# A change to a kernel

A Trainium2 kernel in Tile. Each change is traced through the code before it is run; then its result is given, and at the end why.

## The inputs

The reference program's inputs, by name, type and shape:

~~~text
L0_attn_x: float32 [8, 256, 128]
L0_attn_Wq: float32 [1024, 128]
L0_attn_Wk: float32 [1024, 128]
L0_attn_Wv: float32 [2048, 128]
L0_attn_Wb: float32 [16, 128]
L0_attn_Wa: float32 [16, 128]
L0_attn_A_log: float32 [16]
L0_attn_dt_bias: float32 [16]
L0_attn_Wo: float32 [128, 2048]
L0_attn_conv_q: float32 [1024, 4]
L0_attn_conv_k: float32 [1024, 4]
L0_attn_conv_v: float32 [2048, 4]
L0_ffn_weight: float32 [128, 128]
L1_attn_wq: float32 [128, 128]
L1_attn_wk: float32 [32, 128]
L1_attn_wv: float32 [32, 128]
L1_attn_wo: float32 [128, 128]
L1_ffn_Wr: float32 [8, 128]
L1_ffn_Wg: float32 [8, 512, 128]
L1_ffn_Wu: float32 [8, 512, 128]
L1_ffn_Wd: float32 [8, 128, 512]
~~~

## The kernel

This version passes the check below. Parts that the changes do not touch are left out, as marked.

~~~python
from contextlib import ExitStack
from typing import NamedTuple
import numpy as np
import concourse.bass as bass
import concourse.tile as tile
from concourse import mybir
from concourse._compat import with_exitstack
F32 = mybir.dt.float32
I32 = mybir.dt.int32
AF = mybir.ActivationFunctionType
ALU = mybir.AluOpType
AX = mybir.AxisListType
PSUM = bass.MemoryType.PSUM
DRAM = bass.MemoryType.DRAM
P = 128
B, T, D = 8, 256, 128
NT = B * T // P
H, DK, DV, KW = 16, 64, 128, 4
C = 64
NC = T // C
NPR = H // 2
HP = NPR // 2
NH = NPR // HP
S32 = 32
NKV, GS, HD = 4, 4, 8
E, DFF = 8, 512
NF = DFF // P
TS = T // P
LISTS = (8, 8)
XS = 8
# ... lines 31 to 37 left out
    same = row // C == col // C
# ... lines 39 to 76 left out
class Unit(NamedTuple):
    engine: str
    us: float
    needs: tuple = ()
    take: tuple = ()
    give: tuple = ()
    sets: tuple = ()
    late: float = 0.12
def merge(streams, slots):
    slots = {tag: [0.0] * n for tag, n in slots.items()}
    free, happened = {}, {}
    heads = [[0.0, next(s), s] for s in streams]
    while heads:
        able = []
        for k, (t, u, _) in enumerate(heads):
            short = any(len(slots[x]) < u.take.count(x) for x in u.take)
            if not short and all(e in happened for e in u.needs):
                ready = [happened[e] for e in u.needs] + [min(slots[x]) for x in u.take]
                able.append((max([t, free.get(u.engine, 0.0)] + ready), k))
        first = min(able)[0]
        at, k = min((x for x in able if x[0] <= first + SLACK), key=lambda x: x[1])
        u, stream = heads[k][1:]
        free[u.engine] = at + u.us
        done = at + u.us + u.late
        for x in u.take:
            slots[x].remove(min(slots[x]))
        for x in u.give:
            slots[x].append(done)
        for e in u.sets:
            happened[e] = done
        following = next(stream, None)
        if following is None:
# ... lines 109 to 115 stand in the diff
    mm = nc.tensor.matmul
    cp = ctx.enter_context(tc.tile_pool(name="const", bufs=1))
    x_in = a["x"].rearrange("(n p) d -> p n d", p=P)
    x_out = out.rearrange("(n p) d -> p n d", p=P)
    dram = ctx.enter_context(tc.tile_pool(name="dram", bufs=1, space=DRAM))
    x1 = dram.tile([P, NT, D], F32, name="x1")
    xTd = dram.tile([P, NT * P], F32, name="xTd")
    cst = cp.tile([P, N_CONST, P], F32, name="cst")
    nc.scalar.dma_start(cst, a["cst"])
    wab = cp.tile([P, 2, 2 * NPR], F32, name="wab")
    nc.scalar.dma_start(wab, a["wab"].rearrange("d p g i -> d p (g i)"))
    gate = cp.tile([P, 2, NPR], F32, name="gate")
    for j, name in enumerate(("A_log", "dt_bias")):
        for par in range(2):
            nc.scalar.dma_start(gate[C * par : C * par + C, j, :], a[name][par].partition_broadcast(C))
# ... lines 131 to 135 left out
    le64 = const(C_LE64)[:, :C]
# ... lines 137 to 142 left out
    def over_cols(v, n=P):
        return v.unsqueeze(2).to_broadcast([P, v.shape[1], n])
# ... lines 145 to 157 left out
    wp = gx.enter_context(tc.tile_pool(name="g_w", bufs=1))
# ... lines 159 to 164 left out
    pend = wp.tile(shape, F32, name="pend")
    wo = wp.tile([P, H, D], F32, name="wo")
    with tc.tile_pool(name="g_ln", bufs=2) as lp, tc.tile_pool(name="g_lp", bufs=4, space=PSUM) as pp:
        x = lp.tile([P, NT, D], F32, name="x", bufs=1)
        xT = lp.tile([P, NT * P], F32, name="xT", bufs=1)
# ... lines 170 to 172 left out
        for q in range(4):
            cols = slice(512 * q, 512 * (q + 1))
            xn = lp.tile([P, 4, D], F32, tag="ln_xn", name=f"xna{q}")
            layernorm(x[:, 4 * q : 4 * q + 4, :], xn, lp, f"a{q}")
            ps = pp.tile([P, 4, P], F32, tag="ps", name=f"lnpsa{q}")
# ... lines 178 to 181 left out
        ps = pp.tile([P, NBC, 2 * NPR], F32, tag="ps", name="gateps")
        for t in range(NBC):
            for par in range(2):
                rows = slice(C * par, C * par + C)
                mm(ps[rows, t, :], xT[:, t * C : (t + 1) * C], wab[:, par, :], start=True, stop=True)
        z = lp.tile(shape, F32, tag="rla", name="gate_z")
        e = lp.tile(shape, F32, tag="dm", name="gate_e")
        u = lp.tile(shape, F32, tag="rla", name="gate_u")
        r = lp.tile(shape, F32, tag="dm", name="gate_r")
# ... lines 191 to 198 left out
        nc.vector.scalar_tensor_tensor(e, z, -1.0, z, ALU.mult, ALU.min)
        nc.scalar.activation(e, e, AF.Exp)
        nc.scalar.activation(negA, gate[:, 0, :], AF.Exp)
        nc.vector.tensor_scalar(negA, negA, -1.0, None, ALU.mult)
        nc.vector.tensor_scalar(u, e, 1.0, None, ALU.add)
        nc.vector.scalar_tensor_tensor(e, u, -1.0, e, ALU.add, ALU.subtract)
        nc.vector.reciprocal(r, u)
        nc.vector.tensor_tensor(e, e, r, ALU.mult)
        nc.scalar.activation(u, u, AF.Ln)
        nc.vector.tensor_tensor(u, u, e, ALU.subtract)
        nc.vector.scalar_tensor_tensor(u, z, 0.0, u, ALU.max, ALU.add)
        nc.vector.tensor_tensor(la, u, over_chunks(negA), ALU.mult)
        for lhsT, dst, name in ((le, pin, "pin"), (gt, dec, "dec"), (cross, pend, "pend")):
            ps = pp.tile(shape, F32, tag="ps", name=f"{name}ps")
            mm(ps, lhsT, la, start=True, stop=True)
            nc.scalar.activation(dst, ps, AF.Exp)
    with (
        gx,
        tc.tile_pool(name="g_s", bufs=2) as sp,
        tc.tile_pool(name="g_b", bufs=2) as bp,
# ... lines 219 to 227 stand in the diff
            nc.gpsimd.memset(m, 0.0)
        def rsqrt(dst, src, tag):
            t = bp.tile(list(src.shape), F32, tag="rsq", name=f"rsq{tag}")
            bits = dst.bitcast(I32)
            nc.vector.tensor_scalar(bits, src.bitcast(I32), 1, None, ALU.logical_shift_right)
            nc.vector.tensor_scalar(bits, bits, -1.0, float(0x5F3759DF), ALU.mult, ALU.add)
            for _ in range(3):
                nc.vector.tensor_tensor(t, dst, dst, ALU.mult)
                nc.vector.scalar_tensor_tensor(t, t, -0.5, src, ALU.mult, ALU.mult)
                nc.vector.scalar_tensor_tensor(dst, t, 1.5, dst, ALU.add, ALU.mult)
# ... lines 238 to 243 left out
            )
        def rows(h):
            return slice(C * h, C * h + C)
        def chan(h):
            return rows(1 - h)
        def quad(h, k):
            return slice(C * h + S32 * k, C * h + S32 * k + S32)
# ... lines 251 to 258 stand in the diff
        small = [P, NC, NPR]
        def loads():
            for b, q in enumerate(seqs):
                yield Unit("SP", 0.5, take=("xT",), sets=(("xT", b),), late=2.5)
                q.xT = bp.tile([P, T], F32, tag="xT", name=f"xT{b}")
                nc.sync.dma_start(q.xT, xTd[:, b * T : (b + 1) * T])
        def weights(v):
            kind = "wv" if v else "w"
# ... lines 267 to 273 stand in the diff
            yield Unit("PE", 0.95, needs=needs + (("xT", b),), take=("pa", ytag) + take, give=(wtag,) + give, sets=sets, late=0.35)
            xT = seqs[b].xT
            ps = pa.tile([P, 2, T], F32, tag="pa", name=f"proj{y[1:]}")
            y = sp.tile([P, 2, T], F32, tag=ytag, name=y, bufs=4 if ytag == "y" else 2)
            for j in range(2):
                mm(ps[:, j, :], w()[:, j, :], xT, start=True, stop=True)
# ... lines 280 to 282 left out
            for j, i in enumerate((i0, i1)):
                yield Unit("DVE", 1.17, give=("pa",) if j else ())
                for s in range(1, KW):
                    nc.vector.scalar_tensor_tensor(
                        y[:, j, s:], ps[:, j, : T - s], conv[:, i, KW - 1 - s : KW - s], y[:, j, s:], ALU.mult, ALU.add
                    )
            yield Unit("ACT", 0.53, give=() if ytag == "y" else (ytag,), sets=(("silu", y.name),))
# ... lines 290 to 295 left out
            return y
        def channels(jobs):
            while jobs:
                b, n, i = jobs.pop(0)
                q = seqs[b]
                k = HP * n + i
# ... lines 302 to 308 stand in the diff
                )
                yield Unit("ACT", 0.53, sets=(("sq", b, k),))
                nc.scalar.activation(y, q.kq[n][:, i], AF.Square)
                q.sq[k] = y
        def norms():
            for b, q in enumerate(seqs):
                for n in range(NH):
                    yield Unit(
# ... lines 317 to 323 stand in the diff
                    ps = pb.tile([P, 2 * T], F32, tag="ps", name=f"nr{b}_{n}")
                    for i in range(HP):
                        sums = q.sq[HP * n + i].rearrange("p s t -> p (s t)")
                        mm(ps[S32 * i : S32 * i + S32, :], heads, sums, start=True, stop=True)
                    yield Unit("ACT", 0.47, give=("pb",))
                    nr = sp.tile([P, 2, T], F32, tag="nr", name=f"nr{b}_{n}", bufs=1)
                    nc.scalar.copy(nr.rearrange("p s t -> p (s t)"), ps)
                    yield Unit("PE", 1.0, take=("pb",), late=0.3)
                    nps = pb.tile([P, 2, NC, HP], F32, tag="ps", name=f"nps{b}_{n}")
                    for s in range(2):
                        for c in range(NC):
                            for h in range(2):
                                cols = slice(c * C, (c + 1) * C)
# ... lines 337 to 358 stand in the diff
        def values(jobs):
            while jobs:
                b, i = jobs.pop(0)
                q = seqs[b]
                n = i // HP
                tile_ = {}
                def dst():
# ... lines 366 to 372 stand in the diff
                    2 * NPR + 2 * i,
                    2 * NPR + 2 * i + 1,
                    dst,
                    f"yv{b}_{i}",
                    (("rn", b), ("wv", b, i)) + (() if first else (("vt", b, n),)),
                    take,
                    "yv",
                    "wv",
                    ("xT",) if i == NPR - 1 else (),
                    (("vt", b, n),) if first else (),
                )
                yield Unit("PE", 0.42, take=("pb",), late=0.3)
# ... lines 385 to 394 stand in the diff
                    tag = f"{b}_{c}"
                    yield Unit("POOL", 1.0, take=("rla",))
                    rla = gp.tile([P, NPR, C], F32, tag="rla", name=f"rla{tag}", bufs=1)
                    nc.gpsimd.tensor_tensor(
                        rla,
                        le64.unsqueeze(1).to_broadcast([P, NPR, C]),
                        over_cols(la[:, b * NC + c, :], C),
                        ALU.mult,
                    )
                    yield Unit("PE", 1.08, take=("pb", "dm"), give=() if c else ("rla",), late=0.2)
                    ps = pb.tile([P, NPR, C], F32, tag="ps", name=f"G{tag}")
                    mm(ps, gt, rla, start=True, stop=True)
                    if c > 0:
                        yield Unit("PE", 1.06, take=("pb", "pbs"), give=("rla",), late=0.2)
                        ps2 = pb.tile([P, NPR, C], F32, tag="ps", name=f"pb{tag}")
                        mm(ps2, cross, rla, start=True, stop=True)
                    yield Unit("ACT", 1.2, give=("pb",))
                    q.dm[c] = gp.tile([P, NPR, C], F32, tag="dm", name=f"dm{tag}")
                    nc.scalar.activation(q.dm[c], ps, AF.Exp)
                    if c > 0:
# ... lines 415 to 444 stand in the diff
                    for n in range(NH):
                        give = ("pbs",) if n == NH - 1 else ()
                        yield Unit(
                            "POOL", 0.69, needs=(("kk", b, c, n), ("pbs", b, c)), give=give, sets=(("qs", b, c, n),)
                        )
                        cols = slice(c * C, (c + 1) * C)
                        x = q.kq[n][:, :, 1, cols]
                        nc.gpsimd.tensor_tensor(x, x, q.pbs[c][:, n * HP : (n + 1) * HP], ALU.mult)
        def inverses():
            for b, q in enumerate(seqs):
                yield Unit("PE", 0.22, needs=(("nbh", b),), take=("pb",), late=0.3)
                ps = pb.tile([NC * NPR, P], F32, tag="ps", name=f"nbT{b}")
                nc.tensor.transpose(ps, q.nbh.rearrange("p n c i -> p (n c i)"), ident)
                yield Unit("DVE", 0.25, give=("pb",))
                nbT = gp.tile([NC * NPR, P], F32, tag="nbT", name=f"nbT{b}", bufs=1)
                nc.vector.tensor_copy(nbT, ps)
                yield Unit("SP", 2.5, late=0.1)
                nbd = gp.tile([P, S32], F32, tag="nbd", name=f"nbd{b}", bufs=1)
                for k in range(4):
                    ks = slice(S32 * k, S32 * k + S32)
                    nc.sync.dma_start(nbd[ks], nbT[:, ks])
                yield Unit("SP", 0.8, take=("md",))
                md = gp.tile([P, S32, S32], F32, tag="md", name=f"md{b}", bufs=1)
# ... lines 468 to 477 left out
                nb = gp.tile([P, S32, S32], F32, tag="nb", name=f"nb{b}", bufs=1)
# ... lines 479 to 482 left out
                for s in range(S32 - 1):
                    n, m = s + 1, S32 - 1 - s
                    last = s == S32 - 2
                    yield Unit("POOL", 2 * (0.23 + 0.0019 * n * m), give=("nb",) if last else (), late=0.05)
                    to = tmp[:, : n * m].rearrange("p (j t) -> p j t", t=m)
                    nc.gpsimd.tensor_tensor(
                        to,
                        md[:, :n, s : s + 1].to_broadcast([P, n, m]),
                        nb[:, s : s + 1, s + 1 :].to_broadcast([P, n, m]),
                        ALU.mult,
                    )
                    nc.gpsimd.tensor_tensor(md[:, :n, s + 1 :], md[:, :n, s + 1 :], to, ALU.add)
                yield Unit("SP", 0.5, give=("md",), late=2.5)
                inv = dp.tile([4, NC * NPR, S32, S32], F32, tag="inv", name=f"inv{b}")
                nc.sync.dma_start(inv.rearrange("k b j t -> (k b) j t"), md)
                yield Unit("SP", 2.4, take=("mt",), sets=(("mt", b),), late=2.8)
                q.mt = mts[b % 2]
                for k in range(4):
                    js = slice(S32 * (k % 2), S32 * (k % 2) + S32)
                    nc.sync.dma_start(
                        q.mt[S32 * k : S32 * k + S32, :, :, :, js].rearrange("j n c i t -> j (n c i) t"),
                        inv[k].rearrange("b j t -> j b t"),
# ... lines 505 to 539 stand in the diff
        steps = [(c, n) for c in range(NC) for n in range(NH)]
        def pairs(ps, ro, lhsT, rhs, start=True, stop=True):
            one = start and stop
            return [
                (ps[ro(h), i], lhsT(i, h), rhs(i, h), start and (one or i == 0), stop and (one or i == HP - 1))
                for i in range(HP)
                for h in range(2)
            ]
# ... lines 548 to 558 left out
        def by_tokens(b, s, ps):
            c, n = steps[s]
            cols = slice(c * C, (c + 1) * C)
            kq = seqs[b].kq[n]
            return pairs(ps, rows, lambda i, h: kq[chan(h), i, 0, cols], lambda i, h: ident[chan(h), chan(h)])
        def taking(s):
            c = steps[s][0]
            return (("kb",) if c > 0 else ()) + (("kd",) if c + 1 < NC else ())
        def take_tokens(b, s, ps):
            q = seqs[b]
# ... lines 569 to 575 stand in the diff
                ins = nc.vector.tensor_tensor(q.kd[s], ps, over_cols(dec[:, b * NC + c, hs], C), ALU.mult)
            return ins
# ... lines 578 to 588 stand in the diff
                    if n != which:
                        continue
# ... lines 591 to 597 stand in the diff
                    if c == 0:
# ... lines 599 to 614 stand in the diff
                                ky[:, 0], chan, lambda i, h: q.kb[s + 1][rows(h), i], lambda i, h: q.mt[rows(h), n1, c1, i]
                            )
# ... lines 617 to 637 stand in the diff
                            take=taking(s + 2),
                            give=done,
                            sets=() if against else (("ky", b, s),),
# ... lines 641 to 705 stand in the diff
                    nc.scalar.activation(sq, o, AF.Square)
                    yield Unit(
                        "DVE", 0.6, give=("osq",) + (("mt",) if s + 1 == len(steps) else ()), sets=(("ss", b, c, n),)
                    )
                    nc.vector.tensor_reduce(q.ss[:, c, hs], sq, AX.X, ALU.add)
        def outputs():
            for b, q in enumerate(seqs):
                for t in range(TS):
                    ct = slice(2 * t, 2 * t + 2)
                    if t == 0:
                        yield Unit("SP", 0.5, needs=(("M", b, 1),), late=2.5)
                        xr = bp.tile([P, 2, D], F32, tag="xr", name=f"xr{b}")
                        nc.sync.dma_start(xr, x_in[:, 2 * b : 2 * b + 2, :])
                    yield Unit("DVE", 2.5, needs=tuple(("ss", b, 2 * t + par, n) for par in range(2) for n in range(NH)))
                    if t == 0:
                        eps = bp.tile(small, F32, tag="eps", name=f"eps{b}")
                        nc.vector.tensor_scalar(eps, q.nrm[:, 1], 1e-6, None, ALU.mult)
                        rs = bp.tile(small, F32, tag="rs", name=f"rs{b}")
                    nc.vector.scalar_tensor_tensor(q.ss[:, ct], q.ss[:, ct], 1.0 / DV, eps[:, ct], ALU.mult, ALU.add)
                    rsqrt(rs[:, ct], q.ss[:, ct], f"o{b}_{t}")
                    oT = {}
# ... lines 727 to 747 stand in the diff
                                    yps[rows(par), :],
                                    oT[par, n][:, h // 2, rows(h % 2)],
                                    wo[:, 2 * HP * n + h, :],
# ... lines 751 to 757 stand in the diff
        qjobs = [(b, n, i) for b in range(B) for n, i in pairs_of]
        vjobs = [(b, i) for b in range(B) for i in range(NPR)]
        with tc.manual_schedule():
# ... lines 761 to 785 stand in the diff
        tc.tile_pool(name="t_w", bufs=1) as wp,
        tc.tile_pool(name="t_s", bufs=2) as sp,
        tc.tile_pool(name="t_pp", bufs=4, space=PSUM) as pp,
        tc.tile_pool(name="t_p2", bufs=2, space=PSUM) as p2,
    ):
        xb = [wp.tile([P, TS, D], F32, name=f"x{b}") for b in range(B)]
        for b in range(B):
            nc.sync.dma_start(xb[b], x1[:, TS * b : TS * b + TS, :])
        wf = wp.tile([P, D], F32, name="wf")
# ... lines 795 to 799 left out
        wv = wp.tile([P, NKV * HD], F32, name="wv")
        nc.sync.dma_start(wv, a["wv1"])
        wo1 = wp.tile([P, D], F32, name="wo1")
# ... lines 803 to 812 left out
        for q in range(4):
            cols = slice(q * E * DFF // 4, (q + 1) * E * DFF // 4)
# ... lines 815 to 823 left out
        def normed(x, tag):
            xn = sp.tile([P, TS, D], F32, tag="xn", name=f"xn{tag}", bufs=3)
            layernorm(x, xn, sp, tag)
            ps = pp.tile([P, TS, P], F32, tag="ps", name=f"lnps{tag}")
            for j in range(TS):
                nc.tensor.transpose(ps[:, j, :], xn[:, j, :], ident)
            xT = sp.tile([P, T], F32, tag="xT", name=f"xT{tag}", bufs=3)
            nc.scalar.copy(xT, ps.rearrange("p n t -> p (n t)"))
            return xn, xT
        def scores(b, j, m0, nk, qT, kT):
# ... lines 834 to 836 left out
            for g in range(NKV):
                rows = slice(32 * g, 32 * g + 32)
# ... lines 839 to 864 left out
                tp = pp.tile([P, nk, hb, P], F32, tag="ps", name=f"tp{tag}")
# ... lines 866 to 881 left out
        def context(b, j, nk, aT, va, den, x):
            hb = GS // nk
            av = pp.tile([P, P], F32, tag="ps", name=f"av{b}_{j}")
# ... lines 885 to 897 left out
            rows = sp.tile([P, NKV * GS, HD], F32, tag="rden", name=f"rden{b}_{j}")
            nc.gpsimd.tensor_copy(rows, den.rearrange("p g m -> p (g m)").unsqueeze(2).to_broadcast([P, NKV * GS, HD]))
            db = pp.tile([P, P], F32, tag="ps", name=f"db{b}_{j}")
            mm(db, rows.rearrange("p h d -> p (h d)"), ident, start=True, stop=True)
            nc.vector.tensor_tensor(cx, db, cx, ALU.mult)
            ps = pp.tile([P, D], F32, tag="ps", name=f"ao{b}_{j}")
            mm(ps, cx, wo1, start=True, stop=True)
            nc.vector.tensor_tensor(x[:, j, :], ps, x[:, j, :], ALU.add)
        def attention(b):
            x = xb[b]
            _, xT = normed(x, f"f{b}")
            ps = pp.tile([P, TS, D], F32, tag="ps", name=f"sl{b}")
# ... lines 910 to 913 left out
            _, xT = normed(x, f"t{b}")
            qT = sp.tile([P, T], F32, tag="qT", name=f"qT{b}")
            kT = sp.tile([P, GS, T], F32, tag="kT", name=f"kT{b}")
            ps = pp.tile([P, T], F32, tag="ps", name=f"q1_{b}")
# ... lines 918 to 920 left out
                ps = pp.tile([P, 2, T], F32, tag="ps", name=f"k1_{b}_{i}")
# ... lines 922 to 926 left out
            ps = pp.tile([P, TS, NKV, HD], F32, tag="ps", name=f"v1_{b}")
# ... lines 928 to 954 left out
        def route(b, seg):
            xn, xT = normed(xb[b], f"e{b}")
            n = slice(TS * b - seg.t0, TS * b - seg.t0 + TS)
            nc.sync.dma_start(seg.xn.rearrange("(n p) d -> p n d", p=P)[:, n, :], xn)
            ps = pp.tile([P, TS, E], F32, tag="ps", name=f"lg{b}")
# ... lines 960 to 962 left out
        def choose(seg):
            s, n = seg.s, seg.n
            def small(name):
# ... lines 966 to 997 left out
        def make_lists(seg):
            s, n, kt, hit = seg.s, seg.n, seg.kt, seg.hit
# ... lines 1000 to 1008 left out
            ps = pp.tile([P, n + 1, E], F32, tag="ps", name=f"place{s}")
# ... lines 1010 to 1021 left out
            tiles = tmp("tiles", [E])
# ... lines 1023 to 1030 left out
            first = tmp("first", [2, E])
# ... lines 1032 to 1057 left out
            ps = pp.tile([P, kt], F32, tag="ps", name=f"token{s}")
# ... lines 1059 to 1077 left out
        def experts(seg):
            s = seg.s
            def rows(k):
                tag = f"{s}_{k}"
                xs = sp.tile([P, D], F32, tag="xs", name=f"xs{tag}", bufs=XS)
                got = nc.gpsimd.indirect_dma_start(
                    out=xs,
                    out_offset=None,
                    in_=seg.xn,
                    in_offset=bass.IndirectOffsetOnAxis(ap=seg.tok[:, k : k + 1], axis=0),
                )
                seg.rows.append(got)
                ps = pp.tile([P, P], F32, tag="ps", name=f"xsT{tag}")
                nc.tensor.transpose(ps, xs, ident)
                xsT = sp.tile([P, P], F32, tag="xsT", name=f"xsT{tag}", bufs=3)
                nc.scalar.copy(xsT, ps)
                ev = nc.values_load(
                    seg.ex[0:1, k : k + 1],
                    engines=[mybir.EngineType.PE],
                    min_val=0,
                    max_val=E - 1,
                    skip_runtime_bounds_check_because="at most E - 1 by the minimum that was taken",
                )
                return k, ev, xsT
# ... lines 1102 to 1113 left out
                ps = pp.tile([P, NF, P], F32, tag="ps", name=f"hTp{tag}")
# ... lines 1115 to 1118 left out
                ps = pp.tile([P, D], F32, tag="ps", name=f"o{tag}")
# ... lines 1120 to 1249 left out
~~~

## The check

Each version is built for the chip and then run in the instruction-level simulator with its race detector on. The run must end, and the outputs must be finite and agree with the reference within bounds. A version can fail by a data race, a semaphore race, a deadlock, NaN or inf, wrong values, a read of memory that it has not written, or a refusal by the build. The simulator fills memory that was never written with NaN and refuses most reads of bytes that still belong to an earlier tile. Tile gives a tile its slot at its first write; tiles of one tag take their slots in the order in which the code first writes them, while other ready work may be reordered; a deadlock over slots is found when the kernel is built.

## Change 1, to the kernel above

~~~diff
--- before.py
+++ after.py
@@ -109,7 +109,7 @@
             heads.pop(k)
         else:
             heads[k] = [done, following, stream]
-SLACK = 0.15
+SLACK = 0.05
 @with_exitstack
 def block_kernel(ctx: ExitStack, tc: tile.TileContext, a, out):
     nc = tc.nc
@@ -219,9 +219,7 @@
         tc.tile_pool(name="g_g", bufs=2) as gp,
         tc.tile_pool(name="g_d", bufs=2, space=DRAM) as dp,
         tc.tile_pool(name="g_pa", bufs=2, space=PSUM) as pa,
-        tc.tile_pool(name="g_pb", bufs=2, space=PSUM) as pb,
-        tc.tile_pool(name="g_pk", bufs=1, space=PSUM) as pk,
-        tc.tile_pool(name="g_pp", bufs=3, space=PSUM) as pp,
+        tc.tile_pool(name="g_pb", bufs=6, space=PSUM) as pb,
     ):
         mts = [wp.tile([P, NH, NC, HP, C], F32, name=f"mt{i}") for i in range(2)]
         for m in mts:
@@ -251,8 +249,8 @@
         class Seq:
             def __init__(self):
                 self.w, self.wv, self.sq = [], [], {}
-                self.kq, self.vt, self.S = [None] * NH, [None] * NH, [None] * NH
-                self.dm, self.dz, self.pbs, self.at = {}, {}, {}, {}
+                self.kq, self.vt, self.S = [None] * NH, {}, [None] * NH
+                self.dm, self.pbs, self.at = {}, {}, {}
                 self.kb, self.kd, self.yn = {}, {}, {}
         seqs = [Seq() for _ in range(B)]
         pairs_of = [(n, i) for n in range(NH) for i in range(HP)]
@@ -267,7 +265,7 @@
             for b, q in enumerate(seqs):
                 for k in range(NPR):
                     yield Unit("SP", 0.5, needs=(("xT", b),), take=(kind,), sets=((kind, b, k),), late=2.3)
-                    w = sp.tile([P, 2, P], F32, tag=kind, name=f"{kind}{b}_{k}", bufs=3)
+                    w = sp.tile([P, 2, P], F32, tag=kind, name=f"{kind}{b}_{k}", bufs=2)
                     nc.sync.dma_start(w, a["wqkv"][NPR + k if v else k])
                     (q.wv if v else q.w).append(w)
         def projected(b, w, i0, i1, dst, y, needs, take, ytag, wtag, give=(), sets=()):
@@ -302,7 +300,7 @@
                 take, needs, sets = (("kq",), (), (("kq", b, n),)) if i == 0 else ((), (("kq", b, n),), ())
                 def dst():
                     if q.kq[n] is None:
-                        q.kq[n] = bp.tile([P, HP, 2, T], F32, tag="kq", name=f"kq{b}_{n}", bufs=4)
+                        q.kq[n] = bp.tile([P, HP, 2, T], F32, tag="kq", name=f"kq{b}_{n}", bufs=5)
                     return q.kq[n][:, i]
                 y = yield from projected(
                     b, lambda: q.w[k], NPR + k, k, dst, f"y{b}_{k}", (("w", b, k),) + needs, take, "y", "w", sets=sets
@@ -317,7 +315,7 @@
                         "PE",
                         0.3,
                         needs=tuple(("sq", b, HP * n + i) for i in range(HP)),
-                        take=("pb",),
+                        take=("pb",) + (("nrm",) if n == 0 else ()),
                         give=("y",) * HP,
                         late=1.0,
                     )
@@ -337,22 +335,22 @@
                                 mm(nps[rows(h), s, c, :], nr[:, s, cols], pick[:, h, :], start=True, stop=True)
                     yield Unit("DVE", 0.1, give=("pb",))
                     if n == 0:
-                        q.nrm = bp.tile([P, 2, NC, NPR], F32, tag="nrm", name=f"nrm{b}")
+                        q.nrm = bp.tile([P, 2, NC, NPR], F32, tag="nrm", name=f"nrm{b}", bufs=3)
                     nc.vector.tensor_scalar(
                         q.nrm[:, :, :, n * HP : (n + 1) * HP], nps, 1e-12, None, ALU.max
                     )
                 yield Unit("DVE", 2.5, sets=(("rn", b),))
                 bc = slice(b * NC, (b + 1) * NC)
                 r2 = bp.tile(small, F32, tag="r2", name=f"r2{b}")
-                q.rn = bp.tile(small, F32, tag="rn", name=f"rn{b}")
+                q.rn = bp.tile(small, F32, tag="rn", name=f"rn{b}", bufs=3)
                 rsqrt(q.rn, q.nrm[:, 0], f"k{b}")
                 nc.vector.tensor_tensor(r2, q.rn, q.rn, ALU.mult)
-                q.nbr = bp.tile(small, F32, tag="nbr", name=f"nbr{b}")
+                q.nbr = bp.tile(small, F32, tag="nbr", name=f"nbr{b}", bufs=3)
                 nc.vector.scalar_tensor_tensor(q.nbr, beta[:, bc], -1.0, r2, ALU.mult, ALU.mult)
-                q.nbp = bp.tile(small, F32, tag="nbp", name=f"nbp{b}")
+                q.nbp = bp.tile(small, F32, tag="nbp", name=f"nbp{b}", bufs=3)
                 nc.vector.tensor_tensor(q.nbp, q.nbr, pin[:, bc], ALU.mult)
                 yield Unit("POOL", 0.2, sets=(("nbh", b),))
-                q.nbh = bp.tile([P, NH, NC, HP], F32, tag="nbh", name=f"nbh{b}")
+                q.nbh = bp.tile([P, NH, NC, HP], F32, tag="nbh", name=f"nbh{b}", bufs=3)
                 nc.gpsimd.tensor_copy(
                     q.nbh.rearrange("p n c i -> p c n i"), q.nbr.rearrange("p c (n i) -> p c n i", i=HP)
                 )
@@ -366,7 +364,7 @@
                     tile_["v"] = sp.tile([P, NC, 2, C], F32, tag="vT", name=f"vT{b}_{i}")
                     return tile_["v"].rearrange("p c h t -> p h c t")
                 first = i % HP == 0
-                take = ("vT",) + (("vt",) if first else ())
+                take = ("vT",) + (("vt",) * TS if first else ())
                 yield from projected(
                     b,
                     lambda: q.wv[i],
@@ -385,10 +383,14 @@
                 ps = pb.tile([P, NC, DV], F32, tag="ps", name=f"vps{b}_{i}")
                 for c in range(NC):
                     nc.tensor.transpose(ps[:, c, :], tile_["v"][:, c].rearrange("p h t -> p (h t)"), ident)
-                yield Unit("DVE", 0.6, give=("pb", "vT"), sets=(("v", b, i),))
-                if q.vt[n] is None:
-                    q.vt[n] = bp.tile([P, NC, HP, DV], F32, tag="vt", name=f"vt{b}_{n}", bufs=4)
-                nc.vector.tensor_tensor(q.vt[n][:, :, i % HP, :], ps, over_cols(q.rn[:, :, i], DV), ALU.mult)
+                yield Unit("DVE", 0.7, give=("pb", "vT"), sets=(("v", b, i),))
+                for t in range(TS):
+                    if (n, t) not in q.vt:
+                        q.vt[n, t] = bp.tile([P, 2, HP, DV], F32, tag="vt", name=f"vt{b}_{n}_{t}", bufs=6)
+                    cs = slice(2 * t, 2 * t + 2)
+                    nc.vector.tensor_tensor(
+                        q.vt[n, t][:, :, i % HP, :], ps[:, cs], over_cols(q.rn[:, cs, i], DV), ALU.mult
+                    )
         def decays():
             for b, q in enumerate(seqs):
                 for c in range(NC):
@@ -415,30 +417,29 @@
                         yield Unit("ACT", 0.53, give=("pb",), sets=(("pbs", b, c),))
                         q.pbs[c] = gp.tile([P, NPR, C], F32, tag="pb", name=f"pbs{tag}", bufs=1)
                         nc.scalar.activation(q.pbs[c], ps2, AF.Exp)
-                    yield Unit("POOL", 1.0, take=("dz",), sets=(("dm", b, c),))
-                    q.dz[c] = gp.tile([P, NPR, C], F32, tag="dz", name=f"dz{tag}", bufs=1)
-                    nc.gpsimd.tensor_tensor(q.dz[c], q.dm[c], le64.unsqueeze(1).to_broadcast([P, NPR, C]), ALU.mult)
+                    yield Unit("POOL", 1.0, sets=(("dm", b, c),))
+                    nc.gpsimd.tensor_tensor(q.dm[c], q.dm[c], le64.unsqueeze(1).to_broadcast([P, NPR, C]), ALU.mult)
         def chunks():
             for b, q in enumerate(seqs):
                 for c in range(NC):
                     cols = slice(c * C, (c + 1) * C)
                     for n in range(NH):
-                        take = ("pb", "nlt") if (c, n) == (0, 0) else ("pb",)
+                        take = ("pb", "at") + (("nlt",) if (c, n) == (0, 0) else ())
                         needs = tuple(("sq", b, HP * n + i) for i in range(HP))
                         yield Unit("PE", 0.77, needs=needs + (("dm", b, c),), take=take, late=0.3)
                         if (c, n) == (0, 0):
-                            q.nlt = bp.tile([P, NH, NC, HP, C], F32, tag="nlt", name=f"nlt{b}", bufs=1)
+                            q.nlt = bp.tile([P, NH, NC, HP, C], F32, tag="nlt", name=f"nlt{b}", bufs=2)
                         ps = pb.tile([P, HP, 2, C], F32, tag="ps", name=f"kk{b}_{c}_{n}")
                         for i in range(HP):
                             for h in range(2):
                                 k = q.kq[n][chan(h), i]
                                 mm(ps[rows(h), i], k[:, 0, cols], k[:, :, cols], start=True, stop=True)
-                        give = ("pb",) + (("dm", "dz") if n == NH - 1 else ())
-                        yield Unit("DVE", 0.67, take=("at",), give=give, sets=(("kk", b, c, n),))
+                        give = ("pb",) + (("dm",) if n == NH - 1 else ())
+                        yield Unit("DVE", 0.67, give=give, sets=(("kk", b, c, n),))
                         hs = slice(n * HP, (n + 1) * HP)
                         nc.vector.tensor_tensor(q.nlt[:, n, c], ps[:, :, 0, :], q.dm[c][:, hs], ALU.mult)
-                        q.at[c, n] = bp.tile([P, HP, C], F32, tag="at", name=f"at{b}_{c}_{n}", bufs=16)
-                        nc.vector.tensor_tensor(q.at[c, n], ps[:, :, 1, :], q.dz[c][:, hs], ALU.mult)
+                        q.at[c, n] = bp.tile([P, HP, C], F32, tag="at", name=f"at{b}_{c}_{n}", bufs=14)
+                        nc.vector.tensor_tensor(q.at[c, n], ps[:, :, 1, :], q.dm[c][:, hs], ALU.mult)
         def decayed():
             for b, q in enumerate(seqs):
                 for c in range(1, NC):
@@ -505,35 +506,35 @@
                     )
         def below():
             for b, q in enumerate(seqs):
-                yield Unit("DVE", 1.2, needs=(("mt", b),), take=("nb",))
-                m00 = gp.tile([P, NH, NC, HP, S32], F32, tag="nb", name=f"m00{b}", bufs=1)
+                yield Unit("DVE", 1.2, needs=(("mt", b),), take=("m00",))
+                m00 = gp.tile([P, NH, NC, HP, S32], F32, tag="m00", name=f"m00{b}", bufs=1)
                 nc.vector.transpose(
                     m00.rearrange("p n c i t -> p (n c i) t"),
                     q.mt[:, :, :, :, 0:S32].rearrange("p n c i t -> p (n c i) t"),
                 )
                 for n in range(NH):
-                    yield Unit("PE", 1.35, take=("pk",), give=("nlt", "nb") if n == NH - 1 else (), late=0.3)
-                    ps = pk.tile([P, NC, HP, S32], F32, tag="ps", name=f"X{b}_{n}")
+                    yield Unit("PE", 1.35, take=("pb",), give=("nlt", "m00") if n == NH - 1 else (), late=0.3)
+                    ps = pb.tile([P, NC, HP, S32], F32, tag="ps", name=f"X{b}_{n}")
                     for c in range(NC):
                         for i in range(HP):
                             for h in range(2):
                                 q0 = quad(h, 0)
                                 mm(ps[quad(h, 1), c, i], q.nlt[q0, n, c, i, S32:], m00[q0, n, c, i], start=True, stop=True)
-                    yield Unit("DVE", 1.4, give=("pk",))
-                    xs = gp.tile([P, NC, HP, S32], F32, tag="xs", name=f"xs{b}_{n}")
+                    yield Unit("DVE", 1.4, give=("pb",))
+                    xs = gp.tile([P, NC, HP, S32], F32, tag="xs", name=f"xs{b}_{n}", bufs=1)
                     for h in range(2):
                         q1 = quad(h, 1)
                         nc.vector.tensor_tensor(
                             xs[q1], ps[q1], q.nbh[q1, n].unsqueeze(3).to_broadcast([S32, NC, HP, S32]), ALU.mult
                         )
-                    yield Unit("PE", 1.2, take=("pk",), late=0.3)
-                    ps = pk.tile([P, NC, HP, S32], F32, tag="ps", name=f"M{b}_{n}")
+                    yield Unit("PE", 1.2, take=("pb",), late=0.3)
+                    ps = pb.tile([P, NC, HP, S32], F32, tag="ps", name=f"M{b}_{n}")
                     for c in range(NC):
                         for i in range(HP):
                             for h in range(2):
                                 q1 = quad(h, 1)
                                 mm(ps[quad(h, 0), c, i], xs[q1, c, i], q.mt[q1, n, c, i, S32:], start=True, stop=True)
-                    yield Unit("ACT", 1.15, give=("pk",), sets=(("M", b, n),))
+                    yield Unit("ACT", 1.15, give=("pb",), sets=(("M", b, n),))
                     for h in range(2):
                         q0 = quad(h, 0)
                         nc.scalar.copy(q.mt[q0, n, :, :, S32:], ps[q0])
@@ -569,7 +570,7 @@
             c, n = steps[s]
             hs = slice(n * HP, (n + 1) * HP)
             if c > 0:
-                q.kb[s] = gp.tile([P, HP, C], F32, tag="kb", name=f"kb{b}_{c}_{n}", bufs=3)
+                q.kb[s] = gp.tile([P, HP, C], F32, tag="kb", name=f"kb{b}_{c}_{n}", bufs=2)
                 ins = nc.vector.tensor_tensor(q.kb[s], ps, over_cols(q.nbp[:, c, hs], C), ALU.mult)
             if c + 1 < NC:
                 q.kd[s] = gp.tile([P, HP, C], F32, tag="kd", name=f"kd{b}_{c}_{n}", bufs=4)
@@ -578,11 +579,11 @@
         def recurrence(which):
             for b, q in enumerate(seqs):
                 if which == 0:
-                    yield Unit("PE", 1.0, needs=(("M", b, 0),), take=("pk",), late=0.3)
+                    yield Unit("PE", 1.0, needs=(("M", b, 0),), take=("pb",), late=0.3)
                     q.ss = bp.tile(small, F32, tag="ss", name=f"ss{b}")
-                    ky = pk.tile([P, 2, HP, C], F32, tag="ps", name=f"kt{b}")
+                    ky = pb.tile([P, 2, HP, C], F32, tag="ps", name=f"kt{b}")
                     side_by_side(by_tokens(b, 0, ky[:, 0]), by_tokens(b, 1, ky[:, 1]))
-                    yield Unit("DVE", 0.67, take=taking(0) + taking(1), give=("pk",), sets=(("ky", b, -1),))
+                    yield Unit("DVE", 0.67, take=taking(0) + taking(1), give=("pb",), sets=(("ky", b, -1),))
                     for s in range(2):
                         take_tokens(b, s, ky[:, s])
                 for s, (c, n) in enumerate(steps):
@@ -591,7 +592,6 @@
                     tag = f"{b}_{c}_{n}"
                     hs = slice(n * HP, (n + 1) * HP)
                     cols = slice(c * C, (c + 1) * C)
-                    s_in = q.S[n]
                     against = s + 1 < len(steps) and steps[s + 1][0] > 0
                     tokens = s + 2 < len(steps)
                     needs = (("ky", b, s - 1), ("M", b, n), ("M", b, steps[(s + 1) % len(steps)][1]))
@@ -599,16 +599,16 @@
                         needs += tuple(("v", b, HP * n + i) for i in range(HP))
                     yield Unit(
                         "PE",
-                        1.2 + 0.3 * (against + tokens),
+                        0.8 + 0.3 * (against + tokens),
                         needs=needs,
-                        take=("pp", "pk"),
+                        take=("pb", "pb"),
                         give=("kb",) if against else (),
                         late=0.3,
                     )
-                    ws_ps = pp.tile([P, HP, DV], F32, tag="ps", name=f"W{tag}")
+                    ws_ps = pb.tile([P, HP, DV], F32, tag="ps", name=f"W{tag}")
                     more = []
                     if s + 1 < len(steps):
-                        ky = pk.tile([P, 2, HP, C], F32, tag="ps", name=f"ky{tag}")
+                        ky = pb.tile([P, 2, HP, C], F32, tag="ps", name=f"ky{tag}")
                         if against:
                             n1, c1 = steps[s + 1][1], steps[s + 1][0]
                             more += pairs(
@@ -617,21 +617,21 @@
                         if tokens:
                             more += by_tokens(b, s + 2, ky[:, 1])
                     else:
-                        ky = pk.tile([P, 1], F32, tag="ps", name=f"end{tag}")
+                        ky = pb.tile([P, 1], F32, tag="ps", name=f"end{tag}")
                         more.append((ky[rows(0)], ident[chan(0), chan(0)], ident[chan(0), C : C + 1], True, True))
                     side_by_side(
                         pairs(
                             ws_ps,
                             rows,
                             lambda i, h: q.mt[rows(h), n, c, i],
-                            lambda i, h: q.vt[n][rows(h), c, i],
+                            lambda i, h: q.vt[n, c // 2][rows(h), c % 2, i],
                             stop=c == 0,
                         ),
                         more,
                     )
                     taken = None
                     if tokens:
-                        done = () if against else ("pk",)
+                        done = () if against else ("pb",)
                         yield Unit(
                             "DVE",
                             0.33 * len(taking(s + 2)),
@@ -641,65 +641,64 @@
                         )
                         taken = take_tokens(b, s + 2, ky[:, 1])
                     if s + 1 == len(steps):
-                        yield Unit("ACT", 0.15, give=("pk",), sets=(("ky", b, s),))
+                        yield Unit("ACT", 0.15, give=("pb",), sets=(("ky", b, s),))
                         mark = gp.tile([P, 1], F32, tag="mark", name=f"mark{tag}")
                         taken = nc.scalar.copy(mark[rows(0)], ky[rows(0)])
                     elif against:
-                        yield Unit("ACT", 0.3, take=("yn",), give=("pk",), sets=(("ky", b, s),))
+                        yield Unit("ACT", 0.3, take=("yn",), give=("pb",), sets=(("ky", b, s),))
                         q.yn[s + 1] = gp.tile([P, HP, C], F32, tag="yn", name=f"yn{b}_{s + 1}", bufs=2)
                         ins = nc.scalar.copy(q.yn[s + 1], ky[:, 0])
                         taken = taken or ins
                     if c > 0:
-                        yield Unit("PE", 2.3, needs=(("qs", b, c, n), ("ky", b, s - 1)), take=("pp",), give=("yn",), late=0.3)
-                        o_ps = pp.tile([P, HP, DV], F32, tag="ps", name=f"O{tag}")
+                        yield Unit("PE", 1.5, needs=(("qs", b, c, n), ("ky", b, s - 1)), take=("pb",), give=("yn",), late=0.3)
+                        o_ps = pb.tile([P, HP, DV], F32, tag="ps", name=f"O{tag}")
                         side_by_side(
                             pairs(
-                                o_ps, rows, lambda i, h: q.kq[n][chan(h), i, 1, cols], lambda i, h: s_in[chan(h), i], stop=False
+                                o_ps, rows, lambda i, h: q.kq[n][chan(h), i, 1, cols], lambda i, h: q.S[n][chan(h), i], stop=False
                             ),
                             [],
                         )
                         added, _ = side_by_side(
-                            pairs(ws_ps, rows, lambda i, h: q.yn[s][chan(h), i], lambda i, h: s_in[chan(h), i], start=False), []
+                            pairs(ws_ps, rows, lambda i, h: q.yn[s][chan(h), i], lambda i, h: q.S[n][chan(h), i], start=False), []
                         )
                         for ins in added:
                             order(ins, taken)
-                    yield Unit("ACT", 0.47, take=("ws",), give=("pp",))
-                    ws = gp.tile([P, HP, DV], F32, tag="ws", name=f"ws{tag}", bufs=3)
+                    yield Unit("ACT", 0.47, take=("ws",), give=() if c + 1 < NC else ("pb",))
+                    ws = gp.tile([P, HP, DV], F32, tag="ws", name=f"ws{tag}", bufs=2)
                     nc.scalar.copy(ws, ws_ps)
                     state = c + 1 < NC
                     last = c == NC - 1
                     yield Unit(
                         "PE",
-                        1.9 if state else 1.2,
-                        take=("pp",) * (state + (c == 0)),
+                        1.4 if state else 1.0,
+                        take=("pb",) if c == 0 else (),
                         give=("at",) + (("kd",) if state else ()) + (("kq",) if last else ()),
                         late=0.3,
                     )
                     if c == 0:
-                        o_ps = pp.tile([P, HP, DV], F32, tag="ps", name=f"O{tag}")
+                        o_ps = pb.tile([P, HP, DV], F32, tag="ps", name=f"O{tag}")
                     to_state = []
                     if state:
-                        s_out = gp.tile([P, HP, DV], F32, tag=f"S{n}", name=f"S{tag}")
-                        ps_s = pp.tile([P, HP, DV], F32, tag="ps", name=f"Sp{tag}")
-                        to_state = pairs(ps_s, chan, lambda i, h: q.kd[s][rows(h), i], lambda i, h: ws[rows(h), i])
+                        if c == 0:
+                            q.S[n] = gp.tile([P, HP, DV], F32, tag=f"S{n}", name=f"S{b}_{n}", bufs=1)
+                        S = q.S[n]
+                        to_state = pairs(ws_ps, chan, lambda i, h: q.kd[s][rows(h), i], lambda i, h: ws[rows(h), i])
                     side_by_side(
                         to_state,
                         pairs(o_ps, rows, lambda i, h: q.at[c, n][rows(h), i], lambda i, h: ws[rows(h), i], start=c == 0),
                     )
                     if state and c == 0:
-                        yield Unit("ACT", 0.47, give=("pp",))
-                        nc.scalar.copy(s_out, ps_s)
+                        yield Unit("ACT", 0.47, give=("pb",))
+                        nc.scalar.copy(S, ws_ps)
                     elif state:
-                        yield Unit("DVE", 1.03, give=("pp",))
+                        yield Unit("DVE", 1.03, give=("pb",))
                         for i in range(HP):
                             h = n * HP + i
                             nc.vector.scalar_tensor_tensor(
-                                s_out[:, i], s_in[:, i], pend[:, b * NC + c, h : h + 1], ps_s[:, i], ALU.mult, ALU.add
+                                S[:, i], S[:, i], pend[:, b * NC + c, h : h + 1], ws_ps[:, i], ALU.mult, ALU.add
                             )
-                    if state:
-                        q.S[n] = s_out
-                    o = q.vt[n][:, c]
-                    yield Unit("ACT", 0.47, give=("pp", "ws"))
+                    o = q.vt[n, c // 2][:, c % 2]
+                    yield Unit("ACT", 0.47, give=("pb", "ws"))
                     nc.scalar.copy(o, o_ps)
                     yield Unit("ACT", 0.53, take=("osq",))
                     sq = gp.tile([P, HP, DV], F32, tag="osq", name=f"osq{tag}", bufs=1)
@@ -727,21 +726,22 @@
                     for n in range(NH):
                         for par in range(2):
                             c = 2 * t + par
-                            o = q.vt[n][:, c]
+                            o = q.vt[n, t][:, par]
                             yield Unit("ACT", 1.17)
                             for i in range(HP):
                                 h = n * HP + i
                                 nc.scalar.activation(o[:, i], o[:, i], AF.Copy, scale=rs[:, c, h : h + 1])
-                            yield Unit("PE", 0.52, take=("pp",), give=("vt",) if t and par else (), late=0.3)
-                            ps = pp.tile([P, HP, P], F32, tag="ps", name=f"oTps{b}_{c}_{n}")
+                            yield Unit("PE", 0.52, take=("pb",), give=("vt",) if par else (), late=0.3)
+                            ps = pb.tile([P, HP, P], F32, tag="ps", name=f"oTps{b}_{c}_{n}")
                             for i in range(HP):
                                 nc.tensor.transpose(ps[:, i, :], o[:, i, :], ident)
-                            yield Unit("DVE", 0.6, take=("oT",), give=("pp",))
-                            oT[par, n] = gp.tile([P, HP, P], F32, tag="oT", name=f"oT{b}_{c}_{n}", bufs=3)
+                            yield Unit("DVE", 0.6, take=("oT",), give=("pb",))
+                            oT[par, n] = gp.tile([P, HP, P], F32, tag="oT", name=f"oT{b}_{c}_{n}", bufs=4)
                             nc.vector.tensor_copy(oT[par, n], ps)
-                        yield Unit("PE", 1.9, take=() if n else ("pp",), give=("oT",) * 2, late=0.35)
+                    for n in range(NH):
+                        yield Unit("PE", 1.9, take=() if n else ("pb",), give=("oT",) * 2, late=0.35)
                         if n == 0:
-                            yps = pp.tile([P, D], F32, tag="ps", name=f"yps{b}_{t}")
+                            yps = pb.tile([P, D], F32, tag="ps", name=f"yps{b}_{t}")
                         for h in range(2 * HP):
                             for par in range(2):
                                 mm(
@@ -751,7 +751,7 @@
                                     start=(n == 0 and h == 0),
                                     stop=(n == NH - 1 and h == 2 * HP - 1),
                                 )
-                    yield Unit("DVE", 0.2, give=("pp",))
+                    yield Unit("DVE", 0.2, give=("pb",) + (("nrm",) if t else ()))
                     nc.vector.tensor_tensor(xr[:, t, :], yps, xr[:, t, :], ALU.add)
                 yield Unit("SP", 0.5)
                 nc.sync.dma_start(x1[:, 2 * b : 2 * b + 2, :], xr)
@@ -761,25 +761,25 @@
             merge(
                 [
                     below(),
+                    recurrence(0),
                     chunks(),
-                    decays(),
+                    recurrence(1),
                     decayed(),
+                    weights(False),
                     norms(),
-                    inverses(),
-                    recurrence(0),
-                    recurrence(1),
-                    outputs(),
-                    values(vjobs),
-                    values(vjobs),
                     channels(qjobs),
                     channels(qjobs),
+                    values(vjobs),
+                    outputs(),
                     loads(),
+                    values(vjobs),
                     weights(True),
-                    weights(False),
+                    inverses(),
+                    decays(),
                 ],
                 dict(
-                    xT=2, w=3, wv=3, pa=2, y=4, yv=2, kq=4, pb=2, vT=2, vt=4, rla=1, dm=2, pbs=1, dz=1, nlt=1, at=16,
-                    md=1, nb=1, mt=2, pk=1, pp=3, kb=3, kd=4, yn=2, ws=3, osq=1, oT=3,
+                    xT=2, w=2, wv=2, pa=2, y=4, yv=2, kq=5, pb=6, vT=2, vt=6, rla=1, dm=2, pbs=1, nlt=2, at=14,
+                    nrm=3, md=1, nb=1, m00=1, mt=2, kb=2, kd=4, yn=2, ws=2, osq=1, oT=4,
                 ),
             )
     with (
~~~

### Trace

1. Hunks in order.
- `SLACK` 0.15 to 0.05: tie window of `merge`.
- PSUM pools: `pk` and `pp` go, `pb` becomes 6 banks beside `pa` 2.
- `Seq`: `vt` becomes a dict, `dz` goes.
- `w`/`wv` bufs 3 to 2; `kq` 4 to 5.
- `norms`: new token `nrm`; `nrm`, `rn`, `nbr`, `nbp`, `nbh` get 3 slots.
- `values`: `vt` split per `(n, t)`, 6 slots, `("vt",) * TS` taken.
- `decays`: mask written into `dm` in place.
- `chunks`: `at` taken at the PE unit, `nlt` 2 slots, `at` 14, `nlt` now from masked `dm`.
- `below`: own tag `m00`, `xs` 1 slot, PSUM from `pb`.
- `recurrence`: state product written into `ws_ps`; `S` single and updated in place; `kb` 2, `ws` 2.
- `outputs`: `oT` 4, transposes of both `n` before the projection, `vt` given per tile, `nrm` given at t=1.
- Stream order and token counts.

2. Space. PSUM: `pa` holds `[P, 2, T]` F32, 2048 B, so 2 banks; `pb` 6; total 8 banks, all there are. Largest `pb` tile is 2048 B (`[P, HP, DV]`, `[P, NC, HP, S32]`). SBUF changes per partition: `w`,`wv` -2048; `kq` +8192; `vt` 6x4096 against 4x8192, -8192; the five 3-slot tags +640; `dz` -2048; `nlt` +8192; `at` -2048; `m00` +4096; `xs` -2048; `kb` -1024; `ws` -2048; `S0`,`S1` -4096; `oT` +2048. The sum is -384 B. No growth, so space closes.

3. `vt` indices. `ps[:, cs]` is [P,2,128], `over_cols(q.rn[:, cs, i], DV)` is [P,2,128], and the destination `[:, :, i % HP, :]` is [P,2,128]. Trip i=0 creates (0,0),(0,1); i=4 creates (1,0),(1,1). Readers use `q.vt[n, c // 2][rows(h), c % 2, i]`; c=3 gives (n,1), index 1. The recurrence at c=0 needs all four `("v", b, HP * n + i)`, so each read byte has been written.

4. `vt` tokens. Takes are 2 at i=0 and 2 at i=4; gives are `("vt",) if par` in each (t, n), 4 per sequence. Do releases out of creation order hurt? Sequence 0 creates (0,0),(0,1),(1,0),(1,1), and outputs at t=0 free (0,0) and (1,0). Sequence 1 takes two at i=0, then waits for those two. `merge` counts any two slots; Tile allocates slots from a free pool, so the two free slots serve. A strict ring would make (1,1) of sequence 1 wait on (0,1) of sequence 0, but the described mechanism is a free pool. Closed, with a small residue.

5. Mask in place. ACT writes `q.dm[c]`, POOL multiplies it by `le64`, and the event `("dm", b, c)` is set by that POOL unit; chunks need it. Does `nlt` lose entries that are used? `below` reads rows of `quad(h, 0)` with columns `S32:`, so row index < 32 <= column, kept by a mask j<=t. The inverse reads `nb[:, s : s + 1, s + 1 :]`, again column above row. `at` was already built with that mask in the same orientation. How `nb` is filled is left out, but zeros where entries are not used change nothing. Closed.

6. State product in `ws_ps`. Order: W matmuls, for c>0 the `yn` matmuls, then `nc.scalar.copy(ws, ws_ps)`, then `to_state` into `ws_ps`, then ACT or DVE reads it. `to_state` needs `ws` as its rhs, so it follows the ACT read of the bank. Its flags: `pairs` with default start and stop gives start on every matmul. The Trainium skill on PSUM says such a start clears bits over the bank in the written quadrants, not data; nothing accumulates afterwards, so all four column blocks remain. Do different row tiles meet in one quadrant? `to_state` has lhsT at `rows(h)` and output at `chan(h)`: one row tile per half. The earlier writes of that bank finished before the ACT copy. Closed.

7. Single `S`. At c=0 it is first written by `nc.scalar.copy(S, ws_ps)`. At c=1, O and the `yn` matmuls read `q.S[n]` at trace time; then DVE does `S*pend + ws_ps` in place, same offsets, after those PE reads by Tile's WAR edge. At c=3, `state` is False, only reads. Next sequence's c=0 write in the same stream comes after these reads in code, so `bufs=1` cannot close a cycle. `stt` has one PSUM tensor input, `ws_ps`, with `pend` a scalar: legal.

8. `pb` accounting in a recurrence step. Takes: W and `ky` (2), plus O (1). Gives: `ky` once, in `done` for s=0, in the ACT `yn` unit for s=1..6, in the mark unit for s=7; W by the state read when c<3, or by the `ws` copy unit when c=3; O by its copy. Balanced. Init takes 1 and gives 1. `below`, `norms`, `values`, `chunks`, `inverses`: each take returned without another take between.

9. Hold and wait over the 6 slots. Streams that hold `pb` while asking for something: `decays` (1, awaiting `pb` and `pbs`); each recurrence (at most 2, awaiting `yn`, `kb`, `kd`, `ws`, or 1 while awaiting O); `outputs` holds one awaiting `oT`. With `oT=4` and four transposes before the projection, which gives 2+2, the four takes always find slots. Worst blocked holders: 1+2+2 = 5, leaving one slot. `pbs` is returned by `decayed`, which waits for `kk`; `chunks` can use the free slot. A recurrence awaiting `("qs", b, c, n)` already has `M`, which rests on the inverse of that sequence, so the decays it depends on are past. No cycle.

10. Small tags. `kb`: step 1 gives `kb[2]` at its PE unit before taking `kb[3]`; two suffice. `kd`: s-1, s, s+1, s+2 make 4, as counted. `yn`: step s holds `yn[s]` and takes `yn[s+1]`, 2. `ws`: one per stream. `at`: 8 for a sequence plus 6 ahead; recurrence gives them. `nlt`: taken at (0,0), given at the last X unit. `m00`: taken by DVE, given by the same PE unit. `xs` has no token, but each is written after the M matmuls of the earlier n in one stream.

11. `nrm`. Taken at n=0 by norms, given at t=1 by outputs, whose eps read is at t=0. Sequence 3 waits for outputs of sequence 0. By then `rn` (values), `nbh` (inverses, `below`) and `nbp` (`take_tokens`) of sequence 0 have had their last read emitted. Three slots without their own tokens are covered. Waiting norms hold 4 `y`, blocking only later channels; outputs of sequence 0 depend on none of these. Closed.

12. `outputs` keys. The projection reads `oT[par, n]` for both n after all four are written. `yps` starts at n=0,h=0 per `rows(par)`, separate quadrants, and the accumulation continues at n=1 with no other write in that bank. Closed.

13. Stream reordering. The first `next` on each generator pops jobs in list order: channels 0 and 1, values 0 and 1. Code before first yields reads no unset tile. Weight slots of 2 feed two streams in order. Closed.

14. Weighing. No failing line was found. The riskiest access is `to_state` into `ws_ps` over the bank being copied to `ws`; it closes because `ws[rows(h), i]` is its operand. The residue is the out-of-order release of `vt` and unprinted schedule details. Forecast: a pass.

Verdict before the run: it passes the check (chance of passing: 82 in 100).

### Result

The version passed the check.

## Why change 1 passed

A near version deadlocked:

~~~text
DeadlockException: Deadlock detected!
Tile nrm2_1396 (needed by I-1397, InstTensorScalarPtr from kernel.py::339) is waiting for a slot of tag 'nrm' of pool 'g_b' (bufs=2); all of that tag's slots are held by nrm0_464, nrm1_897.
If the tiles on a line above must be live at the same time, raise bufs= for their tag or give some of them another tag.
  line 1246, in kernel: with tile.TileContext(nc, schedule_with_timeline_sim=True) as tc:
~~~

From that version to this one (the hunks that bear on the fault; 2 others are left out):

~~~diff
--- before.py
+++ after.py
@@ -316,5 +316,5 @@
                         0.3,
                         needs=tuple(("sq", b, HP * n + i) for i in range(HP)),
-                        take=("pb",),
+                        take=("pb",) + (("nrm",) if n == 0 else ()),
                         give=("y",) * HP,
                         late=1.0,
@@ -336,5 +336,5 @@
                     yield Unit("DVE", 0.1, give=("pb",))
                     if n == 0:
-                        q.nrm = bp.tile([P, 2, NC, NPR], F32, tag="nrm", name=f"nrm{b}")
+                        q.nrm = bp.tile([P, 2, NC, NPR], F32, tag="nrm", name=f"nrm{b}", bufs=3)
                     nc.vector.tensor_scalar(
                         q.nrm[:, :, :, n * HP : (n + 1) * HP], nps, 1e-12, None, ALU.max
@@ -752,5 +752,5 @@
                                     stop=(n == NH - 1 and h == 2 * HP - 1),
                                 )
-                    yield Unit("DVE", 0.2, give=("pb",))
+                    yield Unit("DVE", 0.2, give=("pb",) + (("nrm",) if t else ()))
                     nc.vector.tensor_tensor(xr[:, t, :], yps, xr[:, t, :], ALU.add)
                 yield Unit("SP", 0.5)
@@ -780,5 +780,5 @@
                 dict(
                     xT=2, w=2, wv=2, pa=2, y=4, yv=2, kq=5, pb=6, vT=2, vt=6, rla=1, dm=2, pbs=1, nlt=2, at=14,
-                    md=1, nb=1, m00=1, mt=2, kb=2, kd=4, yn=2, ws=2, osq=1, oT=4,
+                    nrm=3, md=1, nb=1, m00=1, mt=2, kb=2, kd=4, yn=2, ws=2, osq=1, oT=4,
                 ),
             )
~~~

The easiest place to break was `nrm`. `norms` first writes it at n == 0, and its last reader is `eps` in `outputs`, `q.nrm[:, 1]`, after the recurrence of chunks 0 and 1. In the old kernel `kq=4` holds two sequences, so sequence 2 could not finish a `kq` half until sequence 0 gave one back at its last chunk; that likely kept two `nrm` slots enough. With `kq=5`, sequence 2 can fill n = 0 early, and `merge` may emit its `nrm` write ahead of the `eps` read of sequence 0.

The near version did that with two slots and no token: `nrm2_1396` waits while `nrm0_464` and `nrm1_897` hold both. The write and the `eps` read are both DVE instructions, so the read that would free `nrm0` likely stands behind the waiting write in the manual order.

The passing version has `bufs=3`, `nrm=3`, `take=("pb",) + (("nrm",) if n == 0 else ())` and a give at t = 1, after that read was emitted. Sequence 2 takes the third slot; sequence 3 cannot be emitted until sequence 0 has given. The deciding rule, from the message and the code: under `tc.manual_schedule()`, where the last read that frees a slot and the write that needs that slot are on one engine, the read must be emitted before the write. The build of the near version stopped at the deadlock, so that version never ran.

On a chip. No chip run of this version is shown, and a pass in the simulator leaves that open.

The trace in hindsight. The forecast was right. Step 11 decided it: the take, the give at t = 1 and the earlier `eps` read close the `nrm` cycle, though it never tied the risk to `kq=5`.

Step 2 is false in "the five 3-slot tags +640": `nrm` is 256 B and the other four 128 B each, so one more slot of each adds 768. Its "The sum is -384 B" is therefore -256 B; space still closes.

Step 5 rested in part on the left-out filling of `nb` and of `le64`. The doubt in step 4 over out-of-order `vt` releases is settled for the build, which found no deadlock.

To carry over. When a change gives one tag more slots so that a producer can run a sequence further ahead, recheck every small tag that producer writes against its latest reader, and see that a token in the merge, matching `bufs`, is given only after that read is emitted.
